# Sparse graph-attention layer in raw Bass: bit-packed adjacency scan, top-8 neighbour lists, indirect row gather and a dense fallback

A Trainium2 kernel in raw Bass, reviewed for correctness before it was run.

## The reference

~~~python
import numpy as np
import jax
import jax.numpy as jnp
def _softmax(x, axis=-1):
    return jax.nn.softmax(x, axis=axis)
def _gelu(x):
    return jax.nn.gelu(x, approximate=True)
def _silu(x):
    return jax.nn.silu(x)
def _sigmoid(x):
    return jax.nn.sigmoid(x)
def _layernorm(x, axis=-1, eps=1e-05):
    m = jnp.mean(x, axis=axis, keepdims=True)
    v = jnp.var(x, axis=axis, keepdims=True)
    return (x - m) / jnp.sqrt(v + eps)
def _scatter_add(tgt, idx, src, axis=0):
    return tgt.at[idx].add(src)
def _segment_sum(src, seg, n):
    return jax.ops.segment_sum(src, seg, n)
kernel_name = 'mk_adj_preln_d1_adj_r2_9be7b9'
def setup_inputs(seed: int=0):
    np.random.seed(seed)
    _w = jnp.asarray
    def _rec_inputs():
        import jax
        import jax.numpy as jnp
        _gk = jax.random.key(seed)
        x = -0.0002928 + 1 * jax.random.normal(jax.random.fold_in(_gk, 1), (8192, 256), jnp.float32)
        _a = jax.random.bernoulli(jax.random.fold_in(_gk, 2), 0.000244141, (8192, 8192))
        _a = jnp.logical_or(_a, jnp.swapaxes(_a, -1, -2))
        _a = jnp.logical_or(_a, jnp.eye(8192, dtype=bool))
        adj = _a.astype(jnp.int32)
        return (x, adj)
    x, adj = _rec_inputs()
    def _L0_gnn_setup():
        import jax, jax.numpy as jnp
        import numpy as np
        N = 4096
        IN_F = 256
        OUT_F = 256
        ALPHA = 0.2
        key = jax.random.key(seed)
        k1, k2, k3, k4, k5 = jax.random.split(key, 5)
        inp = jax.random.normal(k1, (N, IN_F), dtype=jnp.float32)
        adj = jax.random.randint(k2, (N, N), 0, 2, dtype=jnp.int32)
        W1 = jax.random.normal(k3, (IN_F, OUT_F), dtype=jnp.float32) * (1.0 / np.sqrt(IN_F))
        b1 = jnp.zeros((OUT_F,), dtype=jnp.float32)
        a = jax.random.normal(k4, (2 * OUT_F,), dtype=jnp.float32) * (1.0 / np.sqrt(2 * OUT_F))
        a1 = a[:OUT_F]
        a2 = a[OUT_F:]
        b2 = jnp.zeros((), dtype=jnp.float32)
        return {'inp': inp, 'adj': adj, 'W1': W1, 'b1': b1, 'a1': a1, 'a2': a2, 'b2': b2}
    _L0_gnn_all = _L0_gnn_setup()
    _L0_gnn_in = {k: v for k, v in _L0_gnn_all.items() if k in ('W1', 'b1', 'a1', 'a2', 'b2')}
    del _L0_gnn_all
    return {'x': x, 'adj': adj, 'L0_gnn_W1': _L0_gnn_in['W1'], 'L0_gnn_b1': _L0_gnn_in['b1'], 'L0_gnn_a1': _L0_gnn_in['a1'], 'L0_gnn_a2': _L0_gnn_in['a2'], 'L0_gnn_b2': _L0_gnn_in['b2']}
def reference(x, adj, L0_gnn_W1, L0_gnn_b1, L0_gnn_a1, L0_gnn_a2, L0_gnn_b2):
    import jax
    import jax.numpy as jnp
    def _L0_gnn_ref(inp, adj, W1, b1, a1, a2, b2):
        import jax, jax.numpy as jnp
        import numpy as np
        N = 4096
        IN_F = 256
        OUT_F = 256
        ALPHA = 0.2
        h = inp @ W1 + b1
        e = jax.nn.leaky_relu((h @ a1)[:, None] + (h @ a2)[None, :] + b2, ALPHA)
        attention = jnp.where(adj > 0, e, jnp.float32(-1000000000000.0))
        attention = jax.nn.softmax(attention, axis=1)
        h_prime = attention @ h
        return jax.nn.elu(h_prime)
    h = jnp.maximum(_layernorm(x, axis=-1), 0.0)
    x = x + _L0_gnn_ref(h, adj, L0_gnn_W1, L0_gnn_b1, L0_gnn_a1, L0_gnn_a2, L0_gnn_b2)
    return x
_drawn_inputs = setup_inputs
def setup_inputs(seed=0):
    import zlib
    import numpy as np
    out = dict(_drawn_inputs(seed))
    spreads = {'L0_gnn_b1': (0.0, 0.1)}
    factors = {'L0_gnn_a1': 2.805}
    for name, (base, spread) in spreads.items():
        noise = np.random.default_rng([zlib.crc32(name.encode()), seed]).standard_normal(out[name].shape)
        drawn = base * np.exp(spread * noise) if base else spread * noise
        out[name] = jnp.asarray(drawn.astype(out[name].dtype))
    for name, factor in factors.items():
        out[name] = (out[name] * factor).astype(out[name].dtype)
    return out
~~~

## The kernel

A first version; none has passed the check yet.

The kernel computes layernorm, ReLU, the projection and a masked graph attention over 8192 nodes, using the sparsity of the adjacency matrix. TensorE packs the signs of eight adjacency rows into one number per column, and VectorE takes the non-empty columns with max-of-8 into 64 slots per group. GpSimd gathers those rows from a DRAM table, and small block-diagonal matmuls form the weighted sums and the softmax denominator. A device-side flag selects a dense path if a list overflows or the score range is too wide.

~~~python
import numpy as np
import concourse.bass as bass
from concourse import mybir
from contextlib import ExitStack
F32, BF16, I32, I16 = mybir.dt.float32, mybir.dt.bfloat16, mybir.dt.int32, mybir.dt.int16
ALU = mybir.AluOpType
ACT = mybir.ActivationFunctionType
AX = mybir.AxisListType.X
RMAX = bass.bass_isa.ReduceOp.max
P = 128
N, D = 8192, 256
KD = D // P
BITS = 8
PACK_ROWS = P * BITS
PACKS = N // PACK_ROWS
TILES = N // P
TPP = TILES // PACKS
STEP_COLS = N // TPP
SUB = 512
SEGS = 8
SLOTS = P // 2
PAIRS = TPP
GROUP_COLS = 2
WORD = 2 << BITS
EMPTY = (1 << BITS) - 1
LOWEST = 0.5 - EMPTY
S2, ONE = D, D + 1
S1 = D + 1
ROW = D + 1
WIDE = D + 2
ALPHA = 0.2
EPS = 1e-5
MASKED = -1000000000000.0
SPREAD = 60.0
BATCH = 4
BATCHES = TILES // BATCH
JB = 8
class Order:
    def __init__(self, eng, sem, passed, start=0):
        self.eng, self.sem, self.passed, self.n = eng, sem, passed, start
    def link(self, instruction, apart=False):
        instruction.then_inc(self.sem, 1)
        self.n = self.n + 1
        if apart:
            wait_apart(self.eng, self.sem, self.n, self.passed)
        else:
            self.eng.wait_ge(self.sem, self.n)
def wait_apart(eng, sem, value, passed):
    eng.wait_ge(sem, value)
    eng.sem_inc(passed, 1)
def gat_kernel(nc, x, adj, W1, b1, a1, a2, b2, out):
    ctx = ExitStack()
    with ctx:
        def sb(name, shape, dt=F32):
            return ctx.enter_context(nc.sbuf_tensor(name, shape, dt))
        def sem(name):
            return ctx.enter_context(nc.semaphore(name))
        table = nc.dram_tensor("table", (N, ROW), F32, kind="Internal").ap()
        s2_dram = nc.dram_tensor("s2_dram", (TILES, P), F32, kind="Internal").ap()
        adj_sb = sb("adj_sb", [P, 4, BITS, SUB], I32)
        signs = sb("signs", [P, 2, BITS, SUB], BF16)
        gathered = sb("gathered", [P, 2, PAIRS, WIDE])
        s1_max = sb("s1_max", [P, 2, TILES, SLOTS])
        column = sb("column", [P, N], I16)
        key = sb("key", [P, 2, STEP_COLS])
        weights = sb("weights", [P, 2, PAIRS, P])
        row_bit = sb("row_bit", [P, SLOTS, BITS], I32)
        bit_mask = sb("bit_mask", [P, BITS], I32)
        top8 = sb("top8", [P, 2, SEGS, 8])
        winners = sb("winners", [P, TPP, SEGS * 8])
        slots = sb("slots", [P, SLOTS])
        slots_twice = sb("slots_twice", [P, 2, SLOTS])
        words = sb("words", [P, SLOTS], I32)
        words_less = sb("words_less", [P, SLOTS], I32)
        index = sb("index", [P, SLOTS], I32)
        index_now = sb("index_now", [P, 2, PAIRS], I32)
        logits = sb("logits", [P, 2, PAIRS * BITS])
        exps = sb("exps", [P, 2, PAIRS * BITS])
        relu_out = sb("relu_out", [P, 2, D])
        exp_out = sb("exp_out", [P, 2, D])
        x_again = sb("x_again", [P, 2, D])
        result = sb("result", [P, 2, D])
        recip = sb("recip", [P, 2])
        density = sb("density", [P, TILES])
        full = sb("full", [P, 2, PACKS])
        x_in = sb("x_in", [P, 2, BATCH, D])
        normed = sb("normed", [P, BATCH, D])
        acts_t = sb("acts_t", [P, KD, BATCH * P])
        stats = sb("stats", [P, BATCH, 6])
        mean_var = sb("mean_var", [P, BATCH, 2])
        std = sb("std", [P, BATCH])
        rstd = sb("rstd", [P, BATCH])
        w_ext = sb("w_ext", [P, KD, WIDE])
        bias_ext = sb("bias_ext", [P, WIDE])
        a_rows = sb("a_rows", [P, 2, D])
        b2_col = sb("b2_col", [P, 1])
        product = sb("product", [P, D])
        u1_rep = sb("u1_rep", [P, KD, P])
        s_cols = sb("s_cols", [P, TILES, 2])
        ident = sb("ident", [P, P])
        ident_bf = sb("ident_bf", [P, P], BF16)
        scaled = sb("scaled", [P, BITS, P], BF16)
        eps_col = sb("eps_col", [P, 1])
        below = sb("below", [P, 1])
        zero_col = sb("zero_col", [P, 1])
        extremes = sb("extremes", [P, 2])
        bounds = sb("bounds", [P, 2])
        checks = sb("checks", [P, 8])
        flag_f = sb("flag_f", [P, 1])
        flag = sb("flag", [P, 1], I32)
        ps = ctx.enter_context(nc.psum_tensor("ps", [P, 8, SUB], F32))
        turned = ps[:, 0:2, :].rearrange("p k c -> p (k c)")
        h_ps = ps[:, 2:2 + BATCH, 0:WIDE]
        s1_ps = ps[:, 6, :]
        sums = [ps[:, 2 * q:2 * q + 2, :].rearrange("p k c -> p (k c)") for q in range(2)]
        slots_ps = ps[:, 6, 0:P]
        out_ps = [ps[:, 4 + q, 0:WIDE] for q in range(2)]
        adj_in = [sem(f"adj_in{i}") for i in range(4)]
        signs_done = sem("signs_done")
        packs_done = sem("packs_done")
        sums_read = sem("sums_read")
        winners_kept = sem("winners_kept")
        slots_ready = sem("slots_ready")
        slots_turned = sem("slots_turned")
        index_ready = sem("index_ready")
        index_copied = sem("index_copied")
        rows_in = [sem(f"rows_in{i}") for i in range(2)]
        logits_ready = sem("logits_ready")
        exps_ready = sem("exps_ready")
        weights_ready = sem("weights_ready")
        pv_done = sem("pv_done")
        recip_ready = sem("recip_ready")
        acts_done = sem("acts_done")
        x_again_in = [sem(f"x_again_in{i}") for i in range(2)]
        result_ready = sem("result_ready")
        out_stored = [sem(f"out_stored{i}") for i in range(2)]
        list_order = sem("list_order")
        pack_order = sem("pack_order")
        attend_order = sem("attend_order")
        x_in_sem = [sem(f"x_in{i}") for i in range(2)]
        params_in = sem("params_in")
        ident_ready = sem("ident_ready")
        pool_consts = sem("pool_consts")
        scaled_ready = sem("scaled_ready")
        setup_order = sem("setup_order")
        proj_order = sem("proj_order")
        var_ready = sem("var_ready")
        std_ready = sem("std_ready")
        normed_ready = sem("normed_ready")
        turned_ready = sem("turned_ready")
        acts_t_ready = sem("acts_t_ready")
        h_ready = sem("h_ready")
        h_read = sem("h_read")
        table_stored = [sem(f"table_stored{i}") for i in range(2)]
        extremes_ready = sem("extremes_ready")
        bounds_ready = sem("bounds_ready")
        attend_ready = sem("attend_ready")
        checks_ready = sem("checks_ready")
        checks_done = sem("checks_done")
        flag_ready = sem("flag_ready")
        passed = sem("passed")
        g_turn = sem("g_turn")
        g_s2 = sem("g_s2")
        g_s2_stored = sem("g_s2_stored")
        g_s2_in = sem("g_s2_in")
        g_order = sem("g_order")
        g_row_in = sem("g_row_in")
        g_scores = sem("g_scores")
        g_exps = sem("g_exps")
        g_h_in = sem("g_h_in")
        g_block = sem("g_block")
        g_block_ps = sem("g_block_ps")
        g_block_t = sem("g_block_t")
        g_part = sem("g_part")
        g_added = sem("g_added")
        g_low = sem("g_low")
        g_exp_out = sem("g_exp_out")
        g_result = sem("g_result")
        g_stored = sem("g_stored")
        adj_v = adj.rearrange("(b g t) (o s c) -> b o s g t c", g=P, t=BITS, s=2, c=SUB)
        x_batch = x.rearrange("(m i p) f -> m p i f", i=BATCH, p=P)
        table_batch = table.rearrange("(m i p) f -> m p i f", i=BATCH, p=P)
        x_tile = x.rearrange("(k p) f -> k p f", p=P)
        out_tile = out.rearrange("(k p) f -> k p f", p=P)
        h_sb = [gathered[:, q, 0:BATCH, :] for q in range(2)]
        s1_half = s1_max[:, 0, :, :]
        m_half = s1_max[:, 1, :, :]
        flat = adj_sb[:, :, :, :].rearrange("p a t c -> p (a t c)")
        g_row, g_rowf = flat[:, 0:N], flat[:, 0:N].bitcast(F32)
        g_e = flat[:, N:2 * N].bitcast(F32)
        g_s2b = s1_max[:, :, :, :].rearrange("p a t c -> p (a t c)")
        g_h = gathered[:, :, :, :].rearrange("p a t c -> p (a t c)")[:, 0:JB * D].rearrange("p (j f) -> p j f", j=JB)
        g_blk, g_blk_t = weights[:, 0, 0, :], weights[:, 0, 1, :]
        g_acc = weights[:, 1, 0:2, :].rearrange("p a c -> p (a c)")
        table_jb = table.rearrange("(b j p) f -> b p j f", j=JB, p=P)
        block = ctx.enter_context(nc.Block())
        def general_loads(sp):
            sp.wait_ge(g_s2, 1)
            sp.dma_start(s2_dram, product[0:TILES, 0:P]).then_inc(g_s2_stored, 16)
            sp.wait_ge(g_s2_stored, 16)
            sp.dma_start(g_s2b, s2_dram.rearrange("(o i) p -> o (i p)", o=1).broadcast_to([P, N])).then_inc(g_s2_in, 16)
            with sp.Fori(0, TILES) as i:
                wait_apart(sp, g_scores, i, passed)
                wait_apart(sp, g_stored, 16 * i, passed)
                sp.dma_start(g_row, adj.rearrange("(i p) n -> i p n", p=P)[i]).then_inc(g_row_in, 16)
                sp.dma_start(x_again[:, 0, :], x_tile[i]).then_inc(g_row_in, 16)
                with sp.Fori(0, TILES // JB) as jb:
                    wait_apart(sp, g_part, i * TILES + jb * JB, passed)
                    sp.dma_start(g_h, table_jb[jb][:, :, 0:D]).then_inc(g_h_in, 16)
                wait_apart(sp, g_result, i + 1, passed)
                sp.dma_start(out_tile[i], result[:, 0, :]).then_inc(g_stored, 16)
            wait_apart(sp, g_stored, 16 * TILES, passed)
        def general_scalar(act):
            with act.Fori(0, TILES) as i:
                act.wait_ge(g_scores, i + 1)
                nc.scalar.activation(g_e, g_e, ACT.Exp, bias=checks[:, 1:2], accum_out=checks[:, 2:3]).then_inc(g_exps, 1)
                act.wait_ge(g_low, i + 1)
                nc.scalar.activation(exp_out[:, 0, :], exp_out[:, 0, :], ACT.Exp, bias=zero_col[:, :]).then_inc(g_exp_out, 1)
        def general_tensor(pe):
            nc.tensor.transpose(ps[0:TILES, 0, 0:P], s_cols[:, :, 0], ident[:, :]).then_inc(g_turn, 1)
            with pe.Fori(0, TILES) as i:
                with pe.Fori(0, TILES // JB) as jb:
                    for jj in range(JB):
                        u = i * TILES + jb * JB + jj
                        pe.wait_ge(g_block, u + 1)
                        nc.tensor.transpose(ps[:, 1, 0:P], g_blk, ident[:, :]).then_inc(g_block_ps, 1)
                        pe.wait_ge(g_block_t, u + 1)
                        pe.wait_ge(g_h_in, 16 * (i * (TILES // JB) + jb + 1))
                        nc.tensor.matmul(ps[:, 2, 0:D], g_blk_t, g_h[:, jj, :], start=True, stop=True).then_inc(g_part, 1)
        def general_vector(dve):
            order = Order(dve, g_order, passed)
            dve.wait_ge(g_turn, 1)
            nc.vector.tensor_copy(product[0:TILES, 0:P], ps[0:TILES, 0, 0:P]).then_inc(g_s2, 1)
            dve.wait_ge(g_s2_in, 16)
            with dve.Fori(0, TILES) as i:
                order = Order(dve, g_order, passed, i * GENERAL_LINKS)
                dve.wait_ge(g_row_in, 32 * i + 32)
                dve.wait_ge(g_part, i * TILES)
                order.link(nc.vector.tensor_copy(checks[:, 0:1], s_cols[:, bass.ds(i, 1), 1]))
                order.link(nc.vector.tensor_scalar(g_e, g_s2b, checks[:, 0:1], None, ALU.add))
                order.link(nc.vector.scalar_tensor_tensor(g_e, g_e, ALPHA, g_e, ALU.mult, ALU.max))
                order.link(nc.vector.scalar_tensor_tensor(g_e, g_row, 0.0, g_e, ALU.is_gt, ALU.mult))
                order.link(nc.vector.tensor_scalar(g_rowf, g_row, 0.0, MASKED, ALU.is_le, ALU.mult))
                order.link(nc.vector.tensor_tensor(g_e, g_e, g_rowf, ALU.add))
                order.link(nc.vector.reduce_max(checks[:, 3:4], g_e, AX))
                order.link(nc.vector.memset(g_acc, 0.0))
                nc.vector.tensor_scalar(checks[:, 1:2], checks[:, 3:4], -1.0, None, ALU.mult).then_inc(g_scores, 1)
                wait_apart(dve, g_exps, i + 1, passed)
                order.link(nc.vector.reciprocal(checks[:, 4:5], checks[:, 2:3]), apart=True)
                with dve.Fori(0, TILES // JB) as jb:
                    for jj in range(JB):
                        u = i * TILES + jb * JB + jj
                        nc.vector.tensor_copy(g_blk, g_e[:, bass.ds((jb * JB + jj) * P, P)]).then_inc(g_block, 1)
                        dve.wait_ge(g_block_ps, u + 1)
                        nc.vector.tensor_copy(g_blk_t, ps[:, 1, 0:P]).then_inc(g_block_t, 1)
                        dve.wait_ge(g_part, u + 1)
                        nc.vector.tensor_tensor(g_acc, g_acc, ps[:, 2, 0:D], ALU.add).then_inc(g_added, 1)
                        dve.wait_ge(g_added, u + 1)
                dve.wait_ge(g_stored, 16 * i)
                order.link(nc.vector.tensor_scalar(relu_out[:, 0, :], g_acc, checks[:, 4:5], 0.0, ALU.mult, ALU.max))
                nc.vector.tensor_scalar(exp_out[:, 0, :], g_acc, checks[:, 4:5], 0.0, ALU.mult, ALU.min).then_inc(g_low, 1)
                dve.wait_ge(g_exp_out, i + 1)
                order.link(nc.vector.scalar_tensor_tensor(exp_out[:, 0, :], exp_out[:, 0, :], -1.0, relu_out[:, 0, :],
                                                          ALU.add, ALU.add))
                nc.vector.tensor_tensor(result[:, 0, :], exp_out[:, 0, :], x_again[:, 0, :], ALU.add).then_inc(g_result, 1)
        @block.sync
        def _(sp):
            def load_adj(b, j, wait=True):
                for p in range(2):
                    for s in range(2):
                        i = 2 * p + s
                        if wait:
                            wait_apart(sp, signs_done, 16 * b + 4 * j + i + 1, passed)
                        sp.dma_start(adj_sb[:, i, :, :], adj_v[b, 2 * j + p, s]).then_inc(adj_in[i], 16)
            sp.dma_start(w_ext[:, :, 0:D], W1.rearrange("(k p) f -> p k f", p=P)).then_inc(params_in, 16)
            sp.dma_start(a_rows[:, 0, :], a1.rearrange("(o f) -> o f", o=1).broadcast_to([P, D])).then_inc(params_in, 16)
            sp.dma_start(a_rows[:, 1, :], a2.rearrange("(o f) -> o f", o=1).broadcast_to([P, D])).then_inc(params_in, 16)
            sp.dma_start(bias_ext[:, 0:D], b1.rearrange("(o f) -> o f", o=1).broadcast_to([P, D])).then_inc(params_in, 16)
            sp.dma_start(b2_col[:, :], b2.broadcast_to([P, 1])).then_inc(params_in, 16)
            for q in range(2):
                sp.dma_start(x_in[:, q, :, :], x_batch[q]).then_inc(x_in_sem[q], 16)
            load_adj(0, 0, wait=False)
            def store_rows(m, q):
                wait_apart(sp, h_read, 2 * m + q + 1, passed)
                sp.dma_start(table_batch[2 * m + q], h_sb[q][:, :, 0:ROW]).then_inc(table_stored[q], 16)
            with sp.Fori(0, BATCHES // 2 - 1) as m:
                for q in range(2):
                    store_rows(m, q)
                    sp.dma_start(x_in[:, q, :, :], x_batch[2 * m + 2 + q]).then_inc(x_in_sem[q], 16)
            for q in range(2):
                store_rows(BATCHES // 2 - 1, q)
            with sp.Fori(1, TPP // 2) as j:
                load_adj(0, j)
            with sp.Fori(1, PACKS) as b:
                with sp.Fori(0, TPP // 2) as j:
                    load_adj(b, j)
            sp.wait_ge(flag_ready, 1)
            needed = sp.value_load(flag[0:1, 0:1], min_val=0, max_val=1)
            with sp.If(needed != 0):
                general_loads(sp)
            sp.nop()
        @block.gpsimd
        def _(pool):
            pool.memset(ident[:, :], 0.0).then_inc(ident_ready, 1)
            pool.iota(column[:, :], pattern=[[1, N]], base=0, channel_multiplier=0).then_inc(pool_consts, 1)
            pool.wait_ge(ident_ready, 1)
            pool.affine_select(out=ident[:, :], in_=ident[:, :], compare_op=ALU.not_equal, fill=1.0, base=0,
                               pattern=[[-1, P]], channel_multiplier=1).then_inc(ident_ready, 1)
            pool.wait_ge(extremes_ready, 1)
            pool.partition_all_reduce(bounds[:, :], extremes[:, :], P, RMAX).then_inc(bounds_ready, 1)
            for q in range(2):
                pool.wait_ge(table_stored[q], 16 * (BATCHES // 2))
            pool.wait_ge(attend_ready, 1)
            with pool.Fori(0, PACKS) as b:
                wait_apart(pool, index_ready, b + 1, passed)
                with pool.Fori(0, TPP // 2) as j:
                    for p in range(2):
                        k = b * TPP + 2 * j + p
                        pool.wait_ge(pv_done, k + 1)
                        pool.tensor_copy(index_now[:, p, :], index[:, bass.ds((2 * j + p) * PAIRS, PAIRS)])\
                            .then_inc(index_copied, 1)
                        wait_apart(pool, index_copied, k + 1, passed)
                        for q in range(PAIRS):
                            pool.indirect_dma_start(
                                out=gathered[:, p, q, 0:ROW], out_offset=None, in_=table,
                                in_offset=bass.IndirectOffsetOnAxis(ap=index_now[:, p, q:q + 1], axis=0),
                                bounds_check=N - 1, oob_is_err=False).then_inc(rows_in[p], 16)
            pool.wait_ge(checks_ready, 1)
            pool.partition_all_reduce(flag_f[:, :], checks[:, 0:1], P, RMAX).then_inc(checks_done, 1)
            pool.wait_ge(checks_done, 1)
            pool.tensor_copy(flag[:, :], flag_f[:, :]).then_inc(flag_ready, 1)
        @block.scalar
        def _(act):
            act.sem_inc(acts_done, 2)
            act.sem_inc(signs_done, 4)
            with act.Fori(0, BATCHES) as m:
                act.wait_ge(var_ready, m + 1)
                nc.scalar.activation(std[:, :], mean_var[:, :, 1], ACT.Sqrt, bias=eps_col[:, :]).then_inc(std_ready, 1)
                act.wait_ge(turned_ready, m + 1)
                for k in range(KD):
                    last = nc.scalar.activation(acts_t[:, k, :], turned[:, k * BATCH * P:(k + 1) * BATCH * P], ACT.Relu)
                last.then_inc(acts_t_ready, 1)
            def take_signs(b, j, p, s):
                i = 2 * p + s
                n = 16 * b + 4 * j + i
                act.wait_ge(adj_in[i], 64 * b + 16 * j + 16)
                act.wait_ge(packs_done, n + 1)
                nc.scalar.activation(signs[:, s, :, :], adj_sb[:, i, :, :], ACT.Sign,
                                     bias=below[:, :]).then_inc(signs_done, 1)
            def fetch_x(k, p):
                act.wait_ge(result_ready, k + 1)
                act.dma_start(x_again[:, p, :], x_tile[k]).then_inc(x_again_in[p], 16)
            def exponents(k, p):
                act.wait_ge(logits_ready, k + 1)
                nc.scalar.activation(exps[:, p, :], logits[:, p, :], ACT.Exp, bias=zero_col[:, :]).then_inc(exps_ready, 1)
            def normalise(k, p):
                act.wait_ge(recip_ready, k + 1)
                nc.scalar.activation(relu_out[:, p, :], out_ps[p][:, 0:D], ACT.Relu, scale=recip[:, p:p + 1])
                nc.scalar.activation(exp_out[:, p, :], out_ps[p][:, 0:D], ACT.Exp, bias=zero_col[:, :],
                                     scale=recip[:, p:p + 1]).then_inc(acts_done, 1)
            def store(k, p):
                act.wait_ge(result_ready, k + 3)
                act.dma_start(out_tile[k], result[:, p, :]).then_inc(out_stored[p], 16)
            with act.Fori(0, TPP // 2) as j:
                for p in range(2):
                    for s in range(2):
                        take_signs(0, j, p, s)
            with act.Fori(1, PACKS) as b:
                with act.Fori(0, TPP // 2) as j:
                    for p in range(2):
                        k = (b - 1) * TPP + 2 * j + p
                        fetch_x(k, p)
                        take_signs(b, j, p, 0)
                        exponents(k, p)
                        take_signs(b, j, p, 1)
                        normalise(k, p)
                        store(k, p)
            with act.Fori(0, TPP // 2) as j:
                for p in range(2):
                    k = (PACKS - 1) * TPP + 2 * j + p
                    fetch_x(k, p)
                    exponents(k, p)
                    normalise(k, p)
                    store(k, p)
            for p in range(2):
                act.wait_ge(out_stored[p], 16 * (TILES // 2))
            act.wait_ge(flag_ready, 1)
            needed = act.value_load(flag[0:1, 0:1], min_val=0, max_val=1)
            with act.If(needed != 0):
                general_scalar(act)
            act.nop()
        @block.tensor
        def _(pe):
            pe.sem_inc(packs_done, 2)
            pe.sem_inc(pv_done, 2)
            pe.wait_ge(ident_ready, 2)
            with pe.Fori(0, BATCHES) as m:
                pe.wait_ge(normed_ready, m + 1)
                for k in range(KD):
                    for i in range(BATCH):
                        last = nc.tensor.transpose(turned[:, (k * BATCH + i) * P:(k * BATCH + i + 1) * P],
                                                   normed[:, i, k * P:(k + 1) * P], ident[:, :])
                last.then_inc(turned_ready, 1)
                pe.wait_ge(acts_t_ready, m + 1)
                pe.wait_ge(h_read, m)
                for k in range(KD):
                    nc.tensor.matmul(s1_ps, u1_rep[:, k, :], acts_t[:, k, :], start=(k == 0), stop=(k == KD - 1))
                for i in range(BATCH):
                    for k in range(KD):
                        last = nc.tensor.matmul(h_ps[:, i, :], acts_t[:, k, i * P:(i + 1) * P], w_ext[:, k, :],
                                                start=(k == 0), stop=(k == KD - 1))
                last.then_inc(h_ready, 1)
            def add_signs(b, j, p):
                k = TPP * b + 2 * j + p
                pe.wait_ge(sums_read, k + 1)
                for s in range(2):
                    pe.wait_ge(signs_done, 2 * k + s + 5)
                    for t in range(BITS):
                        last = nc.tensor.matmul(sums[p][:, s * SUB:(s + 1) * SUB], scaled[:, t, :], signs[:, s, t, :],
                                                start=(t == 0), stop=(t == BITS - 1))
                    last.then_inc(packs_done, 1)
            def turn_slots(b):
                pe.wait_ge(slots_ready, b + 1)
                nc.tensor.transpose(slots_ps, slots_twice[:, :, :].rearrange("p a c -> p (a c)"), ident[:, :])\
                    .then_inc(slots_turned, 1)
            def weigh(k, p):
                pe.wait_ge(weights_ready, 2 * k + 2)
                pe.wait_ge(acts_done, k + 1)
                for q in range(PAIRS):
                    last = nc.tensor.matmul(out_ps[p], weights[:, p, q, :], gathered[:, p, q, :],
                                            start=(q == 0), stop=(q == PAIRS - 1))
                last.then_inc(pv_done, 1)
            pe.wait_ge(scaled_ready, BITS)
            pe.wait_ge(h_read, BATCHES)
            with pe.Fori(0, TPP // 2) as j:
                for p in range(2):
                    add_signs(0, j, p)
            turn_slots(0)
            with pe.Fori(1, PACKS) as b:
                with pe.Fori(0, TPP // 2) as j:
                    for p in range(2):
                        add_signs(b, j, p)
                        weigh((b - 1) * TPP + 2 * j + p, p)
                turn_slots(b)
            with pe.Fori(0, TPP // 2) as j:
                for p in range(2):
                    weigh((PACKS - 1) * TPP + 2 * j + p, p)
            pe.wait_ge(flag_ready, 1)
            needed = pe.value_load(flag[0:1, 0:1], min_val=0, max_val=1)
            with pe.If(needed != 0):
                general_tensor(pe)
            pe.nop()
        @block.vector
        def _(dve):
            dve.sem_inc(sums_read, 2)
            dve.sem_inc(result_ready, 2)
            nc.vector.memset(eps_col[:, :], EPS)
            nc.vector.memset(below[:, :], -0.5)
            nc.vector.memset(zero_col[:, :], 0.0)
            nc.vector.memset(weights[:, :, :, :], 0.0)
            for t in range(BITS):
                nc.vector.memset(bit_mask[:, t:t + 1], 2 << t)
            dve.wait_ge(params_in, 80)
            setup = Order(dve, setup_order, passed)
            for c, a in ((S2, 1), (S1, 0)):
                for k in range(KD):
                    setup.link(nc.vector.tensor_tensor(product[:, :], w_ext[:, k, 0:D], a_rows[:, a, :], ALU.mult))
                    setup.link(nc.vector.reduce_sum(w_ext[:, k, c:c + 1], product[:, :], AX))
                setup.link(nc.vector.tensor_tensor(product[:, :], bias_ext[:, 0:D], a_rows[:, a, :], ALU.mult))
                setup.link(nc.vector.reduce_sum(bias_ext[:, c:c + 1], product[:, :], AX))
            setup.link(nc.vector.tensor_tensor(bias_ext[:, S1:S1 + 1], bias_ext[:, S1:S1 + 1], b2_col[:, :], ALU.add))
            for k in range(KD):
                setup.link(nc.vector.tensor_copy(u1_rep[:, k, :], w_ext[:, k, S1:S1 + 1].broadcast_to([P, P])))
            dve.wait_ge(ident_ready, 2)
            for t in range(BITS):
                nc.vector.tensor_scalar(scaled[:, t, :], ident[:, :], float(1 << t), None, ALU.mult)\
                    .then_inc(scaled_ready, 1)
            with dve.Fori(0, BATCHES // 2) as half:
                for q in range(2):
                    m = 2 * half + q
                    proj = Order(dve, proj_order, passed, m * PROJ_LINKS)
                    dve.wait_ge(x_in_sem[q], 16 * half + 16)
                    for i in range(BATCH):
                        last = nc.vector.bn_stats(stats[:, i, :], x_in[:, q, i, :])
                    proj.link(last, apart=True)
                    for i in range(BATCH):
                        last = nc.vector.bn_aggr(mean_var[:, i, :], stats[:, i, :])
                    last.then_inc(var_ready, 1)
                    dve.wait_ge(std_ready, m + 1)
                    proj.link(nc.vector.reciprocal(rstd[:, :], std[:, :]))
                    dve.wait_ge(turned_ready, m)
                    for i in range(BATCH):
                        last = nc.vector.tensor_scalar(normed[:, i, :], x_in[:, q, i, :], mean_var[:, i, 0:1],
                                                       rstd[:, i:i + 1], ALU.subtract, ALU.mult)
                    last.then_inc(normed_ready, 1)
                    dve.wait_ge(h_ready, m + 1)
                    dve.wait_ge(table_stored[q], 16 * half)
                    proj.link(nc.vector.tensor_tensor(
                        h_sb[q], h_ps, bias_ext[:, :].rearrange("p (o f) -> p o f", o=1).broadcast_to([P, BATCH, WIDE]), ALU.add))
                    nc.vector.tensor_copy(s_cols[:, bass.ds(m * BATCH, BATCH), :], h_sb[q][:, :, S2:S2 + 2])
                    for g in range(GROUP_COLS):
                        rows = slice(g * SLOTS, (g + 1) * SLOTS)
                        last = nc.vector.tensor_scalar(
                            s1_half[rows, bass.ds(m * BATCH, BATCH), :].rearrange("p i (q t) -> p (i q) t", t=BITS),
                            s1_ps[rows, :].rearrange("p (n g t) -> p n g t", g=GROUP_COLS, t=BITS)[:, :, g, :],
                            bias_ext[rows, S1:S1 + 1], None, ALU.add)
                    last.then_inc(h_read, 1)
            dve.wait_ge(h_read, BATCHES)
            setup.link(nc.vector.reduce_max(extremes[:, 0:1], s_cols[:, :, 0], AX))
            setup.link(nc.vector.tensor_reduce(checks[:, 1:2], s_cols[:, :, 0], AX, ALU.min))
            nc.vector.tensor_scalar(extremes[:, 1:2], checks[:, 1:2], -1.0, None, ALU.mult).then_inc(extremes_ready, 1)
            dve.wait_ge(bounds_ready, 1)
            flat_s1 = s1_half.rearrange("p i c -> p (i c)")
            flat_m = m_half.rearrange("p i c -> p (i c)")
            setup.link(nc.vector.tensor_scalar(flat_m, flat_s1, bounds[:, 0:1], None, ALU.add))
            setup.link(nc.vector.scalar_tensor_tensor(flat_m, flat_m, ALPHA, flat_m, ALU.mult, ALU.max))
            for q in range(2):
                dve.wait_ge(table_stored[q], 16 * (BATCHES // 2))
            setup.link(nc.vector.memset(gathered[:, :, :, 0:D], 0.0))
            setup.link(nc.vector.memset(gathered[:, :, :, S2:S2 + 1], -1e30))
            nc.vector.memset(gathered[:, :, :, ONE:ONE + 1], 1.0).then_inc(attend_ready, 1)
            dve.wait_ge(pool_consts, 1)
            def list_step(b, j, p):
                o, k = 2 * j + p, TPP * b + 2 * j + p
                order = Order(dve, list_order, passed, k * LIST_LINKS)
                dve.wait_ge(packs_done, 2 * k + 4)
                order.link(nc.vector.scalar_tensor_tensor(key[:, p, :], sums[p], LOWEST,
                                                          column[:, bass.ds(o * STEP_COLS, STEP_COLS)], ALU.is_gt, ALU.mult))
                ins = nc.vector.scalar_tensor_tensor(key[:, p, :], key[:, p, :], float(WORD), sums[p], ALU.mult, ALU.add)
                ins.then_inc(sums_read, 1)
                wait_apart(dve, sums_read, k + 3, passed)
                by_seg = key[:, p, :].rearrange("p (c s) -> p s c", s=SEGS)
                for s in range(SEGS):
                    ins = nc.vector.max(top8[:, p, s, :], by_seg[:, s, :])
                order.link(ins)
                nc.vector.tensor_copy(winners[:, bass.ds(o, 1), :].rearrange("p o c -> p (o c)"),
                                      top8[:, p, :, :].rearrange("p s c -> p (s c)")).then_inc(winners_kept, 1)
            def list_pack(b):
                order = Order(dve, pack_order, passed, b * PACK_LINKS)
                flat_w = winners[:, :, :].rearrange("p o c -> p (o c)")
                dve.wait_ge(winners_kept, TPP * b + TPP)
                order.link(nc.vector.reduce_max(full[:, 0, bass.ds(b, 1)],
                                                flat_w.rearrange("p (n e) -> p n e", e=8)[:, :, 7], AX), apart=True)
                for r in range(SLOTS // 8):
                    order.link(nc.vector.max(slots[:, 8 * r:8 * r + 8], flat_w), apart=True)
                    if r < SLOTS // 8 - 1:
                        order.link(nc.vector.match_replace(flat_w, slots[:, 8 * r:8 * r + 8], flat_w, -1e6), apart=True)
                nc.vector.tensor_copy(full[:, 1, bass.ds(b, 1)], slots[:, SLOTS - 1:SLOTS])
                nc.vector.tensor_scalar(
                    slots_twice[:, :, :], slots[:, :].rearrange("p (o c) -> p o c", o=1).broadcast_to([P, 2, SLOTS]),
                    float(EMPTY), None, ALU.add).then_inc(slots_ready, 1)
                dve.wait_ge(slots_turned, b + 1)
                for g in range(GROUP_COLS):
                    rows = slice(g * SLOTS, (g + 1) * SLOTS)
                    ins = nc.vector.tensor_copy(words[rows, :],
                                                slots_ps[rows, :].rearrange("p (n g) -> p n g", g=GROUP_COLS)[:, :, g])
                    order.link(ins)
                order.link(nc.vector.tensor_scalar(words_less[:, :], words[:, :], -1.0, None, ALU.add))
                nc.vector.tensor_scalar(index[:, :], words_less[:, :], WORD.bit_length() - 1, None,
                                        ALU.logical_shift_right).then_inc(index_ready, 1)
                order.link(nc.vector.tensor_tensor(
                    row_bit[:, :, :], words[:, :].rearrange("p (n o) -> p n o", o=1).broadcast_to([P, SLOTS, BITS]),
                    bit_mask[:, :].rearrange("p (o t) -> p o t", o=1).broadcast_to([P, SLOTS, BITS]), ALU.bitwise_and))
            def make_logits(k, j, p):
                order = Order(dve, attend_order, passed, k * ATTEND_LINKS)
                dve.wait_ge(rows_in[p], 16 * PAIRS * (tile_half(k, j) + 1))
                lg = logits[:, p, :]
                order.link(nc.vector.tensor_tensor(
                    lg.rearrange("p (q t) -> p q t", t=BITS),
                    s1_half[:, bass.ds(k, 1), :].rearrange("p o (q t) -> p (o q) t", t=BITS),
                    gathered[:, p, :, S2:S2 + 1].broadcast_to([P, PAIRS, BITS]), ALU.add))
                order.link(nc.vector.scalar_tensor_tensor(lg, lg, ALPHA, lg, ALU.mult, ALU.max))
                nc.vector.tensor_tensor(lg, lg, m_half[:, bass.ds(k, 1), :].rearrange("p o c -> p (o c)"),
                                        ALU.subtract).then_inc(logits_ready, 1)
                return order
            def make_weights(k, j, p):
                dve.wait_ge(exps_ready, k + 1)
                dve.wait_ge(pv_done, k + 1)
                for g in range(GROUP_COLS):
                    rows = slice(g * SLOTS, (g + 1) * SLOTS)
                    step = P + GROUP_COLS * BITS
                    flat_w = weights[rows, p, :, :].rearrange("p q c -> p (q c)")
                    dst = diagonal(flat_w, g * BITS, step)
                    nc.vector.scalar_tensor_tensor(
                        dst, row_bit[rows, bass.ds((2 * j + p) * PAIRS, PAIRS), :], 0.0,
                        exps[rows, p, :].rearrange("p (q t) -> p q t", t=BITS), ALU.is_gt, ALU.mult)\
                        .then_inc(weights_ready, 1)
            def finish(k, j, p, order):
                dve.wait_ge(pv_done, k + 3)
                nc.vector.tensor_copy(density[:, bass.ds(k, 1)], out_ps[p][:, ONE:ONE + 1])
                nc.vector.reciprocal(recip[:, p:p + 1], out_ps[p][:, ONE:ONE + 1]).then_inc(recip_ready, 1)
                dve.wait_ge(acts_done, k + 3)
                dve.wait_ge(x_again_in[p], 16 * (tile_half(k, j) + 1))
                dve.wait_ge(out_stored[p], 16 * tile_half(k, j))
                order.link(nc.vector.tensor_scalar(exp_out[:, p, :], exp_out[:, p, :], 1.0, -1.0, ALU.min, ALU.add))
                order.link(nc.vector.tensor_tensor(relu_out[:, p, :], relu_out[:, p, :], x_again[:, p, :], ALU.add))
                nc.vector.tensor_tensor(result[:, p, :], relu_out[:, p, :], exp_out[:, p, :], ALU.add)\
                    .then_inc(result_ready, 1)
            with dve.Fori(0, TPP // 2) as j:
                for p in range(2):
                    list_step(0, j, p)
            list_pack(0)
            with dve.Fori(1, PACKS) as b:
                with dve.Fori(0, TPP // 2) as j:
                    for p in range(2):
                        k = (b - 1) * TPP + 2 * j + p
                        tile_half = lambda k, j, b=b: (b - 1) * (TPP // 2) + j
                        order = make_logits(k, j, p)
                        list_step(b, j, p)
                        make_weights(k, j, p)
                        finish(k, j, p, order)
                list_pack(b)
            with dve.Fori(0, TPP // 2) as j:
                for p in range(2):
                    k = (PACKS - 1) * TPP + 2 * j + p
                    tile_half = lambda k, j: (PACKS - 1) * (TPP // 2) + j
                    order = make_logits(k, j, p)
                    make_weights(k, j, p)
                    finish(k, j, p, order)
            after = Order(dve, setup_order, passed, setup.n)
            after.link(nc.vector.reduce_max(checks[:, 2:3], full[:, :, :].rearrange("p a b -> p (a b)"), AX))
            after.link(nc.vector.tensor_scalar(checks[:, 2:3], checks[:, 2:3], LOWEST, None, ALU.is_gt))
            after.link(nc.vector.tensor_reduce(checks[:, 3:4], density[:, :], AX, ALU.min))
            after.link(nc.vector.tensor_scalar(checks[:, 3:4], checks[:, 3:4], 0.0, None, ALU.is_le))
            after.link(nc.vector.tensor_tensor(checks[:, 4:5], bounds[:, 0:1], bounds[:, 1:2], ALU.add))
            after.link(nc.vector.tensor_scalar(checks[:, 4:5], checks[:, 4:5], SPREAD, None, ALU.is_gt))
            after.link(nc.vector.tensor_tensor(checks[:, 5:6], checks[:, 2:3], checks[:, 3:4], ALU.max))
            nc.vector.tensor_tensor(checks[:, 0:1], checks[:, 5:6], checks[:, 4:5], ALU.max).then_inc(checks_ready, 1)
            dve.wait_ge(flag_ready, 1)
            needed = dve.value_load(flag[0:1, 0:1], min_val=0, max_val=1)
            with dve.If(needed != 0):
                general_vector(dve)
            dve.nop()
PROJ_LINKS = 3
LIST_LINKS = 2
PACK_LINKS = 1 + (SLOTS // 8) + (SLOTS // 8 - 1) + GROUP_COLS + 2
ATTEND_LINKS = 4
GENERAL_LINKS = 11
def diagonal(flat, start, step):
    ap = flat[:, start:start + BITS].rearrange("p (o t) -> p o t", o=1)
    dims = [list(d) for d in ap.ap]
    return bass.AP(tensor=ap.tensor, offset=ap.offset, ap=[dims[0], [step, PAIRS], [1, BITS]])
_INS = ["x", "adj", "L0_gnn_W1", "L0_gnn_b1", "L0_gnn_a1", "L0_gnn_a2", "L0_gnn_b2"]
def kernel(**inputs):
    import concourse.bacc as _bacc
    from concourse.bass_utils import run_bass_kernel_spmd as _run
    nc = _bacc.Bacc("TRN2", target_bir_lowering=False, num_devices=1)
    arrays, args = {}, []
    for name in _INS:
        a = np.ascontiguousarray(inputs[name])
        if a.ndim == 0:
            a = a.reshape(1, 1)
        arrays[name] = a
        args.append(nc.dram_tensor(name, a.shape, mybir.dt.from_np(a.dtype), kind="ExternalInput").ap())
    out = nc.dram_tensor("out", (N, D), F32, kind="ExternalOutput").ap()
    gat_kernel(nc, *args, out)
    return _run(nc, [arrays], core_ids=[0]).results[0]["out"]
~~~

## The check

The check is the build for the chip, then a run in the instruction-level simulator with its race detector on. The run must end, and the outputs must be finite and agree with the reference within bounds. The ways it can end:

A. it passes
B. a data race: two accesses to the same memory (SBUF, PSUM or DRAM) that nothing orders, a PSUM bank conflict among them
C. a semaphore race: a wait that different increments can meet, or an increment or clear that is not ordered with a wait and can change what the wait sees
D. deadlock or hang: instructions wait on each other for ever, whether the build finds the cycle, the simulator stops, or the run times out
E. NaN or inf turns up in an output or on the way
F. wrong values: finite, but they differ from the reference by more than the check allows
G. a read of memory that was never written or still holds another tile's data, or an access out of bounds
H. the build refuses the kernel: no space, an operand or instruction that the hardware rules do not allow, or a check of the builder such as low-precision accumulation
I. the chip stops the program with an error

## The review, before the run

**Space.** The SBUF tensors add up to about 207,200 bytes per partition, against roughly 208 KiB (212,992) usable. PSUM uses all eight banks. In the main loop, `sums` holds banks 0–3, `out_ps` 4–5 and `slots_ps` 6. The projection uses 0–1, 2–5 and 6, and PE crosses over only after `pe.wait_ge(h_read, BATCHES)`.

**Projection.** Three links per batch match `PROJ_LINKS`. `normed` is rewritten after `turned_ready >= m`, and `h_ps` and `s1_ps` after `h_read >= m`. `h_sb[q]` waits for `table_stored[q] >= 16*half`. `x_in` is reloaded only after `h_read >= 2m+q+1`. Safe.

**Sign stream.** With n = 2k+s, ACT waits for `packs_done >= n+1`. The start value is 2, so matmul group n-2 is done and `signs[s]` is free. PE waits for `2k+s+5` with start value 4, which is exact. SP waits for n+1, so sign n-4 is done and `adj_sb[i]` is free. `adj_in[i]` reaches 64b+16j+16 with one DMA in flight.

**Lists.** DVE waits for `packs_done >= 2k+4`, both halves. PE reuses `sums[p]` at `sums_read >= k+1`, so tile k-2 has been read. `list_pack` makes 1+8+7+2+2 = 20 links, equal to `PACK_LINKS`. Every same-engine read after write in this chain has a link or another semaphore behind it.

**Gather.** `pool.wait_ge(pv_done, k+1)` means tile k-2 has been multiplied, which frees `gathered[p]` and `index_now[p]`. `rows_in[p]` is awaited at its full 128 per tile, and the next eight DMAs cannot start before that. `index` is rewritten only after DVE has finished the pack's eight tiles.

**Attention.** `weights_ready` 2k+2, `acts_done` k+1 and k+3, `recip_ready` k+1 and `result_ready` k+1 and k+3 all agree with their initial increments. Four links match `ATTEND_LINKS`. DVE and ACT reads of one `out_ps` bank are ordered by `recip_ready`.

**Deadlock.** PE needs sign (k+8, 1), which ACT makes after `exponents(k)`. That needs `make_logits(k)` and the gather, hence only `weigh(k-2)`, already issued. `turn_slots(b)` follows the pack's last `weigh`, so no cycle appears.

**Encoding.** Keys are column·512 + sum, at most 4,194,047, exact in fp32. Neighbouring columns cannot collide: 255 is below 512-253. Empty slots give word 0, then -1, and the logical shift gives 8,388,607, which the gather skips. The row left behind is finite: it is memset, or an older row. Its weight is `(0 > 0) * exp`, which is zero. The -1e30 seed gives exp 0, not inf or NaN.

**Layout.** Pair q, half g, bit t maps to row 16q+8g+t in `s1_half`, `words`, `row_bit` and `diagonal` alike. The diagonal ends at 7·144+16 = 1024, inside the row.

**Uninitialised reads.** The three memsets cover all 258 columns of `gathered`. `density`, `full` and `s_cols` are filled. `ident_bf` is never read.

**Numerics.** The shift by leaky(s1 + max s2) bounds logits at 0. Self-loops keep the denominator positive. A group averages about 40 columns for 64 slots, so the fallback is possible but unlikely. Its eleven links and its counts also agree.

**Least trust.** The build deserves the least trust. SP, GpSimd and some DVE waits use `wait_apart`, which puts a `sem_inc` between a register-valued wait and the next instruction. On ACT, `fetch_x` and `store` put `act.wait_ge(result_ready, ...)` directly before a DMA. If that separation is a requirement of DMA instructions, these two break it. The int16 `iota`, the mixed-dtype `scalar_tensor_tensor` operands and the hand-built `bass.AP` are further places where the builder could object. After that comes the detector's view of unlinked DVE writes such as `bit_mask` and `full[:, 1, ...]`, which rely on in-order completion under a later increment.

Chances: A 0.45, B 0.12, C 0.04, D 0.04, E 0.02, F 0.06, G 0.04, H 0.21, I 0.02.

Forecast: A

## The result

The version passed the check.

## Why

The check passed, so none of the failures feared in the review occurred in that run. No earlier try and no run with a part left out is shown. The explanation below therefore rests on counting through the code, and every slip named is not run.

**Sign stream.** Let n = 16b+4j+2p+s, which equals 2k+s. `signs_done` starts at 4 and `packs_done` at 2.
- ACT's `act.wait_ge(packs_done, n + 1)` means matmul groups 0 to n-2 are done, and n-2 was the last user of `signs[s]`.
- PE's `pe.wait_ge(signs_done, 2 * k + s + 5)` means sign n is written.
- SP's wait for `n + 1` means sign n-4 has been read out of `adj_sb[i]`.

Had the ACT wait been `n`, sign n could overwrite a buffer that group n-2 was still reading.

**Packed sums.** DVE waits for `2 * k + 4`, which is the start value plus both halves of tile k. PE reuses `sums[p]` only at `sums_read >= k + 1`, when tile k-2 has been read. The increment sits on the second `scalar_tensor_tensor`, which is the last reader of `sums[p]`. On the first one, it would have released the banks one read too early.

**Gather.** `pool.wait_ge(pv_done, k + 1)` frees both `gathered[p]` and `index_now[p]`, because tile k-2 has been multiplied. Eight DMAs share `rows_in[p]`, but DVE waits for the whole total, `16 * PAIRS * (tile_half(k, j) + 1)`. Tile k+2 cannot start its DMAs until tile k is multiplied, so no later increment can fill an earlier count. A wait after fewer than eight DMAs would have been ambiguous.

**Order across engines.** In the steady loop DVE runs `make_logits(k)`, then `list_step(b, j, p)` for tile k+8. ACT runs `exponents(k, p)`, then `take_signs(b, j, p, 1)`. `list_step` needs that second sign, and ACT reaches it only after `logits_ready`. With the two DVE calls exchanged, DVE would wait in `list_step` for a sign that ACT issues after `exponents`, while ACT waited there for logits that DVE issues later.

**Output tiles.** `acts_done >= k + 1` frees `out_ps[p]` for both readers, since ACT normalises only after `recip_ready`, behind DVE's two reads. `result_ready >= k + 1` frees `x_again[p]`. `out_stored` guards `result[p]`.

**Encoding.** A filled slot becomes 512·column + 2·bits after `EMPTY` is added. This is at most 4,194,302 and exact in fp32. Subtracting 1 before the shift keeps the column and sends an empty slot to -1, hence 8,388,607, beyond `bounds_check=N - 1`. Without the subtraction an empty slot would fetch row 0, although its zero word would still give zero weight.

**Stale and empty rows.** `gathered` is filled over all 258 columns before `attend_ready`, so skipped rows stay finite. `weights` is cleared once, and `diagonal` always writes the same cells.

**Range.** Logits are shifted to at most 0. A spread of s2 above `SPREAD` sets the flag, so wherever the sparse result is kept a self-loop weighs at least about e^-60 and does not underflow.

**Not settled.** Nothing shown tells whether the flag was set, so it is open which path made the compared output. The margin of the comparison is not shown either. Nor is the reason why some waits go through `wait_apart` and others do not.

## On a chip

No chip run is shown. The Trainium skill's page "ScalarE: Activation LUTs" says that Exp and Sqrt are table fits, off by up to 165 and 58 ULP on [1,2). That the gather skips out-of-range indices and still raises `rows_in` by the full count rests on the code's use of `bounds_check` and on the simulator pass alone.

## The review in hindsight

The forecast of A was right. The deciding steps were the exact counts with their initial increments ("The start value is 2", "start value 4") and the cross-engine chain under "Deadlock", which traced the gather behind the second sign of tile k+8 back to `weigh(k-2)`. ACT also runs `store` of tile k-1 before that sign, which needs `weigh(k-1)`; PE has issued that one before `add_signs` of tile k+8 too.

The build was named as least trusted, with the plain `act.wait_ge(result_ready, ...)` before a DMA in `fetch_x` and `store` as the first doubt. The build and the run accepted that wait. The review rightly kept that doubt conditional, since no line in the kernel states such a requirement.

One step was too short: "Self-loops keep the denominator positive." A self-loop sets a bit, but its exponential could still underflow if the scores were spread far enough. The sparse path also needs `SPREAD = 60.0`, and the check `density` ≤ 0 behind it. Both lines are in the code and support the same conclusion.

## What to carry to other kernels

For hand-written semaphores, write each wait as start value plus finished trips, and name the last reader that this count proves done. When several DMAs share one semaphore, check that the wait asks for the full total and that none of the next round can start before that total has landed. The Trainium skill's page "DMA: Bandwidth & Descriptors" explains that a smaller count can be met by another DMA's engines. When work for two tiles is interleaved on several engines, write each engine's order side by side and check that no engine waits for something that another issues behind a wait for what the first issues later.
